# A change to a kernel

A Trainium2 kernel in raw Bass. Each change is traced through the code before it is run; then its result is given, and at the end why.

## The inputs

The reference program's inputs, by name, type and shape:

~~~text
x: float32 [16, 128, 128]
fside_Bx1x1024x16_0: float32 [16, 1, 128, 16]
cond_1024: float32 [16, 128]
L0_cond_W: float32 [128, 128]
L0_cond_fc_bias: float32 [128]
L0_ffn_W1: float32 [512, 128]
L0_ffn_b1: float32 [512]
L0_ffn_W2: float32 [128, 512]
L0_ffn_b2: float32 [128]
L1_cond_Wxz: float32 [128, 128]
L1_cond_bxz: float32 [128]
L1_cond_Whz: float32 [128, 128]
L1_cond_bhz: float32 [128]
L1_cond_Wxr: float32 [128, 128]
L1_cond_bxr: float32 [128]
L1_cond_Whr: float32 [128, 128]
L1_cond_bhr: float32 [128]
L1_cond_Wxh: float32 [128, 128]
L1_cond_bxh: float32 [128]
L1_cond_Whh: float32 [128, 128]
L1_cond_bhh: float32 [128]
L1_cond_Whq: float32 [128, 128]
L1_cond_bhq: float32 [128]
L1_ffn_router_w: float32 [32, 128]
L1_ffn_router_b: float32 [32]
L1_ffn_weights1: float32 [32, 128, 32]
L1_ffn_bias1: float32 [32, 32]
L1_ffn_weights2: float32 [32, 32, 128]
L1_ffn_bias2: float32 [32, 128]
~~~

## The kernel

This version passes the check below. Lines that stand in the diff are not repeated here, as marked.

~~~python
from contextlib import ExitStack
import numpy as np
import concourse.bass as bass
from concourse import mybir
F32 = mybir.dt.float32
BF16 = mybir.dt.bfloat16
F16 = mybir.dt.float16
U32 = mybir.dt.uint32
ALU = mybir.AluOpType
ACT = mybir.ActivationFunctionType
AX = mybir.AxisListType
B, T, C = 16, 128, 128
R = 16
FF = 4 * C
NF = FF // C
E, HE = 32, 32
NE = E * HE // 128
STEPS = 16
K = T // STEPS
N = STEPS * B
EPS = 1e-5
LOW_RANK_SCALE = 1.0 / (C * R)
OFF = 1e30
V_FC, V_COND, V_B1, V_B2, V_BHQ, V_E1 = 0, 1, 1 + B, 1 + B + NF, 2 + B + NF, 3 + B + NF
NV = V_E1 + NE
WXR, WXZ, WXH, WHR, WHZ, WHH, WHQ = range(7)
GATES = 3
def cols(k, n=N):
    return slice(k * n, (k + 1) * n) if isinstance(k, int) else bass.ds(k * n, n)
def build(nc, xT, vT, early, vectors, ffn, gru, gate_bias, consts, expand, router,
          w1, w2, bias2, outT):
    ctx = ExitStack()
    with ctx:
        def sb(name, shape, dt=F32):
            return ctx.enter_context(nc.sbuf_tensor(name, shape, dt))
        def bank(name):
            return ctx.enter_context(nc.psum_tensor(name, [128, 512], F32))
        def sem(name):
            return ctx.enter_context(nc.semaphore(name))
        x_sb = sb("x_sb", [128, B, T])
        v_sb = sb("v_sb", [R, B, C])
        wt_sb = sb("wt_sb", [128, C])
        vec = sb("vec", [128, NV])
        ffn_sb = sb("ffn_sb", [128, 2, FF])
        gru_sb = sb("gru_sb", [128, 7, C])
        gb_sb = sb("gb_sb", [3, 2, GATES, C])
        const_sb = sb("const_sb", [128, 128 + 96 + 3])
        expand_sb = sb("expand_sb", [E, NE * 128])
        router_sb = sb("router_sb", [128, 2, E])
        w1_sb = sb("w1_sb", [128, NE * 128])
        w2_sb = sb("w2_sb", [128, NE, C])
        b2_sb = sb("b2_sb", [96, C])
        weff = sb("weff", [128, B, C])
# ... lines 54 to 74 stand in the diff
        b2part = sb("b2part", [96, 3, C], BF16)
# ... lines 76 to 84 stand in the diff
        pen = sb("pen", [128, 2, 96], BF16)
        penT = sb("penT", [E, N], BF16)
        maskT = sb("maskT", [96, N], BF16)
        res = sb("res", [128, 2, N])
        r_sb = sb("r_sb", [128, 2, B])
        z_sb = sb("z_sb", [128, 2, B])
        cand = sb("cand", [128, 2, B])
        keep = sb("keep", [128, 2, B])
        rh = sb("rh", [128, 2, B])
        zh = sb("zh", [128, 2, B])
        m = sb("m", [128, 2, B])
        rh_p = sb("rh_p", [128, 2, 2, B], F16)
        zh_p = sb("zh_p", [128, 2, 2, B], F16)
        m_p = sb("m_p", [128, 2, 2, B], F16)
        R_bank = [bank("R0"), bank("R1")]
        ZH_bank = [bank("ZH0"), bank("ZH1")]
        F_bank = [bank("F0"), bank("F1")]
        O_bank = bank("O")
        L_bank = bank("L")
        maskT_ps = L_bank[:, 320:320 + N // 2].bitcast(BF16)
        x_in = [sem(f"x_in{i}") for i in range(4)]
        v_in, early_in, vec_in, ffn_in, gru_in = (sem(n) for n in
            ("v_in", "early_in", "vec_in", "ffn_in", "gru_in"))
        gb_in, const_in, expand_in, router_in, w1_in, w2_in, b2_in = (sem(n) for n in
            ("gb_in", "const_in", "expand_in", "router_in", "w1_in", "w2_in", "b2_in"))
        ones_set = sem("ones_set")
        vv_mm, weff_made, pre_mm, pre_made, g_made = (sem(n) for n in
            ("vv_mm", "weff_made", "pre_mm", "pre_made", "g_made"))
        bias_made, asum_made, gamma_mm, thr_step, below_made, wq_made = (sem(n) for n in
            ("bias_made", "asum_made", "gamma_mm", "thr_step", "below_made", "wq_made"))
        gb_step, b2_step, ident_made, expand_made = (sem(n) for n in
            ("gb_step", "b2_step", "ident_made", "expand_made"))
        ffn_hid_mm, ffn_relu, ffn_out_mm, x1_made = (sem(n) for n in
            ("ffn_hid_mm", "ffn_relu", "ffn_out_mm", "x1_made"))
        proj_mm = sem("proj_mm")
        whq_mm, y2_made, logit_mm, logits_made, top_made, idx_made, pen_made = (sem(n) for n in
            ("whq_mm", "y2_made", "logit_mm", "logits_made", "top_made", "idx_made", "pen_made"))
        turn_mm, masks_made, exp_hid_mm, exp_relu, exp_out_mm, res_made, out_sent = (sem(n) for n in
            ("turn_mm", "masks_made", "exp_hid_mm", "exp_relu", "exp_out_mm", "res_made", "out_sent"))
        r_mm, z_mm, cand_mm = sem("r_mm"), sem("z_mm"), sem("cand_mm")
        r_made, z_made, cand_made = sem("r_made"), sem("z_made"), sem("cand_made")
        keep_made, h_made = sem("keep_made"), sem("h_made")
# ... lines 127 to 133 stand in the diff
                par, t = 1 - par, STEPS - 1
            return hist[:, par, t * B:(t + 1) * B]
        @block.sync
        def _(sp):
            sp.dma_start(v_sb[:], vT).then_inc(v_in, 16)
            for i in range(4):
                sp.dma_start(x_sb[:, 4 * i:4 * i + 4, :], xT[:, 4 * i:4 * i + 4, :]).then_inc(x_in[i], 16)
            sp.dma_start(gb_sb[:], gate_bias).then_inc(gb_in, 16)
            sp.dma_start(const_sb[:], consts).then_inc(const_in, 16)
            sp.dma_start(router_sb[:], router).then_inc(router_in, 16)
            sp.dma_start(w2_sb[:], w2).then_inc(w2_in, 16)
            sp.dma_start(b2_sb[:], bias2).then_inc(b2_in, 16)
            def store(f, par):
                sp.wait_ge(res_made, f + 1)
                sp.dma_start(outT[:, cols(f)], res[:, par, :]).then_inc(out_sent, 16)
                sp.wait_ge(out_sent, 16 * f + 16)
            for f in range(K):
                store(f, f % 2)
        @block.gpsimd
# ... lines 153 to 158 stand in the diff
            act.dma_start(vec[:], vectors).then_inc(vec_in, 16)
            act.dma_start(ffn_sb[:], ffn).then_inc(ffn_in, 16)
            act.dma_start(gru_sb[:], gru).then_inc(gru_in, 16)
            act.dma_start(expand_sb[:], expand).then_inc(expand_in, 16)
# ... lines 163 to 169 stand in the diff
                nc.scalar.activation(y_sb[:], L_bank[:, 0:N], ACT.Identity,
# ... lines 171 to 177 stand in the diff
                nc.scalar.activation(g[:].rearrange("p (t b) -> p b t", b=B)[:, 4 * i:4 * i + 4, :],
                                     pre[:, i % 2, :, :], ACT.Gelu).then_inc(g_made, 1)
            for j in range(NF):
                ffn_hidden_relu(0, j)
            def gru_chunk(k, par, experts, ffn):
                for t in range(STEPS):
                    p = t % 2
                    act.wait_ge(r_mm, k * STEPS + t + 1)
                    nc.scalar.activation(r_sb[:, p, :], R_bank[par][:, t * B:(t + 1) * B],
                                         ACT.Sigmoid).then_inc(r_made, 1)
                    act.wait_ge(z_mm, k * STEPS + t + 1)
                    nc.scalar.activation(z_sb[:, p, :], ZH_bank[par][:, t * B:(t + 1) * B],
                                         ACT.Sigmoid).then_inc(z_made, 1)
                    if experts and t == 1:
                        y_evacuate(k - 1)
                    act.wait_ge(cand_mm, k * STEPS + t + 1)
                    nc.scalar.activation(cand[:, p, :], ZH_bank[par][:, N + t * B:N + (t + 1) * B],
                                         ACT.Tanh).then_inc(cand_made, 1)
                    if ffn and t < NF:
                        ffn_hidden_relu(k + 1, t)
                    if experts and 7 <= t < 7 + NE:
                        expert_relu(k - 1, t - 7)
            gru_chunk(0, 0, False, True)
            for k in range(1, K - 1):
                gru_chunk(k, k % 2, True, True)
            gru_chunk(K - 1, (K - 1) % 2, True, False)
            y_evacuate(K - 1)
            for c in range(NE):
                expert_relu(K - 1, c)
        @block.vector
        def _(dve):
            def x1_evacuate(n):
                dve.wait_ge(ffn_out_mm, n + 1)
                nc.vector.scalar_tensor_tensor(
                    out=x1[:, cols(n)].rearrange("p (t b) -> p t b", b=B),
                    in0=O_bank[:, 0:N].rearrange("p (t b) -> p t b", b=B),
                    scalar=vec[:, V_B2:V_B2 + 1],
                    in1=x_sb[:, :, cols(n, STEPS)].rearrange("p b t -> p t b"),
                    op0=ALU.add, op1=ALU.add).then_inc(x1_made, 1)
            def logits(q):
                dve.wait_ge(logit_mm, q + 1)
                nc.vector.tensor_tensor(
                    lg[:], L_bank[:, N:N + 2 * E].rearrange("p (i e) -> p i e", i=2),
                    router_sb[:, 1:2, :].broadcast_to([128, 2, E]), ALU.add).then_inc(logits_made, 1)
            def best_logit(q):
                dve.wait_ge(logits_made, q + 1)
                for i in range(2):
                    nc.vector.max(top[:, i, :], lg[:, i, :]).then_inc(top_made, 1)
            def best_expert(q):
                dve.wait_ge(top_made, 2 * q + 2)
                for i in range(2):
                    nc.vector.max_index(idx[:, i, :], top[:, i, :], lg[:, i, :]).then_inc(idx_made, 1)
            def penalties(q):
                dve.wait_ge(idx_made, 2 * q + 2)
                for i in range(2):
                    nc.vector.tensor_scalar(pen[:, i, :], const_sb[:, 128:224], idx[:, i, 0:1], 1.0,
                                            ALU.is_equal, ALU.subtract).then_inc(pen_made, 1)
            def masks(q):
                dve.wait_ge(turn_mm, q + 1)
                nc.vector.tensor_copy(penT[:], maskT_ps[0:E, :]).then_inc(masks_made, 1)
                nc.vector.tensor_scalar(maskT[:], maskT_ps[0:96, :], 1.0, None, ALU.add).then_inc(masks_made, 1)
            def finish(f, par):
                dve.wait_ge(exp_out_mm, f * NE + NE)
                if not isinstance(f, int) or f >= 2:
                    dve.wait_ge(out_sent, f * 16 - 16)
# ... lines 243 to 248 stand in the diff
            h0 = vec[:, V_COND:V_COND + B]
            nc.vector.tensor_copy(hist[:, 1, (STEPS - 1) * B:N], h0).then_inc(h_made, 1)
            nc.vector.tensor_copy(m_p[:, 0, 0, :], h0).then_inc(m_hi, 1)
            dve.wait_ge(m_hi, 1)
            nc.vector.tensor_tensor(m_p[:, 0, 1, :], h0, m_p[:, 0, 0, :], ALU.subtract).then_inc(m_lo, 1)
            dve.wait_ge(early_in, 16)
            for i in range(4):
                dve.wait_ge(vv_mm, i + 1)
                nc.vector.scalar_tensor_tensor(
                    out=weff[:, 4 * i:4 * i + 4, :],
                    in0=[F_bank[0], F_bank[1], R_bank[0], R_bank[1]][i][:].rearrange("p (b c) -> p b c", b=4),
                    scalar=LOW_RANK_SCALE,
                    in1=wt_sb[:].rearrange("p (o c) -> p o c", o=1).broadcast_to([128, 4, C]),
                    op0=ALU.mult, op1=ALU.add).then_inc(weff_made, 1)
            dve.wait_ge(ffn_in, 16)
            nc.vector.tensor_reduce(asum[:], ffn_sb[:], AX.X, ALU.add,
                                    apply_absolute_value=True).then_inc(asum_made, 1)
            dve.wait_ge(bias_made, 1)
            for i in range(4):
                dve.wait_ge(pre_mm, i + 1)
                if i >= 2:
                    dve.wait_ge(g_made, i - 1)
                nc.vector.tensor_tensor(
                    pre[:, i % 2, :, :],
                    [ZH_bank[0], ZH_bank[1], O_bank, L_bank][i][:].rearrange("p (b t) -> p b t", b=4),
                    seq_bias[:, 4 * i:4 * i + 4].rearrange("p (b o) -> p b o", o=1).broadcast_to([128, 4, T]),
                    ALU.add).then_inc(pre_made, 1)
                if i == 0:
                    dve.wait_ge(gamma_mm, 1)
                    nc.vector.tensor_scalar(gam[:], F_bank[0][:, 0:2], 1.0 / (FF * C), EPS,
                                            ALU.mult, ALU.add).then_inc(thr_step, 1)
                    dve.wait_ge(thr_step, 1)
                    nc.vector.tensor_scalar(thr[:], gam[:], 0.5, None, ALU.mult).then_inc(thr_step, 1)
                    nc.vector.tensor_scalar(nthr[:], gam[:], -0.5, None, ALU.mult).then_inc(thr_step, 1)
                    dve.wait_ge(thr_step, 3)
                if i < 2:
                    nc.vector.tensor_scalar(below[:, i, :], ffn_sb[:, i, :], nthr[:, i:i + 1], None,
                                            ALU.is_lt).then_inc(below_made, 1)
                else:
                    dve.wait_ge(below_made, i - 1)
# ... lines 289 to 298 stand in the diff
            nc.vector.tensor_tensor(gsum[:], flat[:, 0, :], flat[:, 1, :], ALU.add).then_inc(gb_step, 1)
            dve.wait_ge(gb_step, 1)
            nc.vector.tensor_copy(gpart[:, 0, :], gsum[:]).then_inc(gb_step, 1)
            dve.wait_ge(gb_step, 2)
            nc.vector.tensor_tensor(gres[:, 0, :], gsum[:], gpart[:, 0, :], ALU.subtract).then_inc(gb_step, 1)
            dve.wait_ge(gb_step, 3)
            nc.vector.tensor_copy(gpart[:, 1, :], gres[:, 0, :]).then_inc(gb_step, 1)
            dve.wait_ge(gb_step, 4)
            nc.vector.tensor_tensor(gres[:, 1, :], gres[:, 0, :], gpart[:, 1, :], ALU.subtract).then_inc(gb_step, 1)
            dve.wait_ge(gb_step, 5)
            nc.vector.tensor_copy(gpart[:, 2, :], gres[:, 1, :]).then_inc(gb_step, 1)
            pick = const_sb[:, 224:227]
            nc.vector.tensor_scalar(gpick[:, 0, :], gpart[:, 0, :], pick[0:3, 0:1], None, ALU.mult).then_inc(gb_step, 1)
            dve.wait_ge(gb_step, 7)
            nc.vector.scalar_tensor_tensor(out=gpick[:, 1, :], in0=gpart[:, 1, :], scalar=pick[0:3, 1:2],
                                           in1=gpick[:, 0, :], op0=ALU.mult, op1=ALU.add).then_inc(gb_step, 1)
            dve.wait_ge(gb_step, 8)
# ... lines 316 to 328 stand in the diff
                    dve.wait_ge(b2_step, 1)
                    nc.vector.tensor_tensor(b2res[:, 0, :], b2_sb[:], b2part[:, 0, :], ALU.subtract).then_inc(b2_step, 1)
                if t == 8:
                    dve.wait_ge(b2_step, 2)
                    nc.vector.tensor_copy(b2part[:, 1, :], b2res[:, 0, :]).then_inc(b2_step, 1)
                if t == 9:
                    dve.wait_ge(b2_step, 3)
                    nc.vector.tensor_tensor(b2res[:, 1, :], b2res[:, 0, :], b2part[:, 1, :], ALU.subtract).then_inc(b2_step, 1)
                if t == 10:
                    dve.wait_ge(b2_step, 4)
                    nc.vector.tensor_copy(b2part[:, 2, :], b2res[:, 1, :]).then_inc(b2_step, 1)
                if t == 11:
                    dve.wait_ge(b2_step, 5)
# ... lines 342 to 348 stand in the diff
                    step = k * STEPS + t
                    dve.wait_ge(h_made, step + 1)
                    dve.wait_ge(r_made, step + 1)
                    nc.vector.tensor_tensor(rh_p[:, p, 0, :], r_sb[:, p, :], h_old, ALU.mult).then_inc(rh_hi, 1)
                    nc.vector.tensor_tensor(rh[:, p, :], r_sb[:, p, :], h_old, ALU.mult).then_inc(rh_full, 1)
                    dve.wait_ge(rh_hi, step + 1)
                    dve.wait_ge(rh_full, step + 1)
                    nc.vector.tensor_tensor(rh_p[:, p, 1, :], rh[:, p, :], rh_p[:, p, 0, :],
                                            ALU.subtract).then_inc(rh_lo, 1)
                    dve.wait_ge(z_made, step + 1)
                    nc.vector.tensor_tensor(zh_p[:, q, 0, :], z_sb[:, p, :], h_old, ALU.mult).then_inc(zh_hi, 1)
                    nc.vector.tensor_tensor(zh[:, q, :], z_sb[:, p, :], h_old, ALU.mult).then_inc(zh_full, 1)
                    nc.vector.tensor_scalar(keep[:, p, :], z_sb[:, p, :], -1.0, 1.0,
                                            ALU.mult, ALU.add).then_inc(keep_made, 1)
                    dve.wait_ge(zh_hi, step + 1)
                    dve.wait_ge(zh_full, step + 1)
                    nc.vector.tensor_tensor(zh_p[:, q, 1, :], zh[:, q, :], zh_p[:, q, 0, :],
                                            ALU.subtract).then_inc(zh_lo, 1)
                    dve.wait_ge(keep_made, step + 1)
                    dve.wait_ge(cand_made, step + 1)
                    nc.vector.tensor_tensor(m_p[:, q, 0, :], keep[:, p, :], cand[:, p, :], ALU.mult).then_inc(m_hi, 1)
                    nc.vector.tensor_tensor(m[:, q, :], keep[:, p, :], cand[:, p, :], ALU.mult).then_inc(m_full, 1)
                    dve.wait_ge(m_hi, step + 2)
                    dve.wait_ge(m_full, step + 1)
                    nc.vector.tensor_tensor(m_p[:, q, 1, :], m[:, q, :], m_p[:, q, 0, :],
                                            ALU.subtract).then_inc(m_lo, 1)
                    nc.vector.tensor_tensor(h_new, zh[:, q, :], m[:, q, :], ALU.add).then_inc(h_made, 1)
                    if first:
# ... lines 377 to 437 stand in the diff
                for i in range(2):
                    ins = nc.tensor.transpose(maskT_ps[0:96, i * 128:(i + 1) * 128], pen[:, i, :], ident[:])
                ins.then_inc(turn_mm, 1)
            def expert_hidden(q, c):
                if c == 0:
                    pe.wait_ge(masks_made, 2 * q + 2)
# ... lines 444 to 461 stand in the diff
                    ins = mm([F_bank[0], F_bank[1], R_bank[0], R_bank[1]][i][:, (b % 4) * C:(b % 4 + 1) * C],
                             v_sb[:, b, :], v_sb[:, b, :], start=True, stop=True)
                ins.then_inc(vv_mm, 1)
            for i in range(4):
                pe.wait_ge(weff_made, i + 1)
                pe.wait_ge(x_in[i], 16)
                for b in range(4 * i, 4 * i + 4):
                    ins = mm([ZH_bank[0], ZH_bank[1], O_bank, L_bank][i][:, (b % 4) * T:(b % 4 + 1) * T],
                             weff[:, b, :], x_sb[:, b, :], start=True, stop=True)
                ins.then_inc(pre_mm, 1)
                if i == 0:
# ... lines 473 to 479 stand in the diff
            ffn_hidden(0, 1)
            ffn_out(0, 0)
            ffn_hidden(0, 2)
            ffn_out(0, 1)
# ... lines 484 to 490 stand in the diff
            def gru_chunk(k, par, first, experts, ffn, fin):
                for t in range(STEPS):
                    q = t % 2
                    step = k * STEPS + t
                    at = slice(t * B, (t + 1) * B)
                    r_out, z_out = R_bank[par][:, at], ZH_bank[par][:, at]
                    if not (first and t == 0):
                        pe.wait_ge(zh_lo, step)
                        product(r_out, 0, zh_p[:, q, 0, :])
                        product(r_out, 0, zh_p[:, q, 1, :], low=True)
                    pe.wait_ge(m_hi, step + 1)
                    product(r_out, 0, m_p[:, q, 0, :])
                    if not (first and t == 0):
                        product(z_out, 1, zh_p[:, q, 0, :])
                        product(z_out, 1, zh_p[:, q, 1, :], low=True)
                    product(z_out, 1, m_p[:, q, 0, :])
                    pe.wait_ge(m_lo, step + 1)
                    product(r_out, 0, m_p[:, q, 1, :], low=True).then_inc(r_mm, 1)
# ... lines 509 to 516 stand in the diff
                        expert_hidden(k - 1, t - 7)
                    if ffn and t == 15:
                        project(k + 1, 1 - par, 2)
                    pe.wait_ge(z_made, step + 1)
                    pe.wait_ge(rh_hi, step + 1)
                    c_out = ZH_bank[par][:, N + t * B:N + (t + 1) * B]
                    product(c_out, 2, rh_p[:, q, 0, :])
                    pe.wait_ge(rh_lo, step + 1)
# ... lines 525 to 536 stand in the diff
                        project(k + 1, 1 - par, 1)
# ... lines 538 to 544 stand in the diff
                gru_chunk(k, k % 2, False, True, True, True)
            gru_chunk(K - 1, (K - 1) % 2, False, True, False, True)
            pe.wait_ge(h_made, K * STEPS + 1)
            whq(K - 1, (K - 1) % 2)
            router_logits(K - 1)
            turn_masks(K - 1)
            expert_hidden(K - 1, 0)
            expert_hidden(K - 1, 1)
            pe.wait_ge(res_made, K - 1)
            for c in range(NE):
                expert_out(K - 1, c)
                if c + 2 < NE:
                    expert_hidden(K - 1, c + 2)
def kernel(x, fside_Bx1x1024x16_0, cond_1024, L0_cond_W, L0_cond_fc_bias, L0_ffn_W1, L0_ffn_b1,
           L0_ffn_W2, L0_ffn_b2, L1_cond_Wxz, L1_cond_bxz, L1_cond_Whz, L1_cond_bhz, L1_cond_Wxr,
           L1_cond_bxr, L1_cond_Whr, L1_cond_bhr, L1_cond_Wxh, L1_cond_bxh, L1_cond_Whh, L1_cond_bhh,
           L1_cond_Whq, L1_cond_bhq, L1_ffn_router_w, L1_ffn_router_b, L1_ffn_weights1,
           L1_ffn_bias1, L1_ffn_weights2, L1_ffn_bias2):
    import concourse.bacc as bacc
    from concourse.bass_utils import run_bass_kernel_spmd
    a = np.asarray
    f32 = np.float32
    rows = [a(L0_cond_fc_bias)[None], a(cond_1024), a(L0_ffn_b1).reshape(NF, 128), a(L0_ffn_b2)[None],
            a(L1_cond_bhq)[None], a(L1_ffn_bias1).reshape(NE, 128)]
    arrays = {
        "xT": a(x).transpose(2, 0, 1),
        "vT": a(fside_Bx1x1024x16_0)[:, 0].transpose(2, 0, 1),
        "early": a(L0_cond_W).T,
        "vectors": np.concatenate(rows, 0).T,
        "ffn": np.stack([a(L0_ffn_W1).T, a(L0_ffn_W2).T.reshape(NF, 128, C).transpose(1, 0, 2).reshape(128, FF)], 1),
        "gru": np.stack([a(w).T for w in (L1_cond_Wxr, L1_cond_Wxz, L1_cond_Wxh, L1_cond_Whr,
                                          L1_cond_Whz, L1_cond_Whh, L1_cond_Whq)], 1),
        "gate_bias": np.stack([np.stack([np.stack([a(L1_cond_bxr), a(L1_cond_bxz), a(L1_cond_bxh)]),
                                         np.stack([a(L1_cond_bhr), a(L1_cond_bhz), a(L1_cond_bhh)])])] * 3),
        "consts": np.concatenate([np.eye(128, dtype=f32), np.tile(np.arange(E, dtype=f32), (128, 3)),
                                  np.eye(128, 3, dtype=f32)], 1),
        "expand": np.repeat(np.eye(E, dtype=f32), HE, axis=1),
        "router": np.stack([a(L1_ffn_router_w).T, np.stack([a(L1_ffn_router_b)] * 128)], 1),
        "w1": a(L1_ffn_weights1).transpose(1, 0, 2).reshape(C, E * HE),
        "w2": a(L1_ffn_weights2).reshape(NE, 128, C).transpose(1, 0, 2),
        "bias2": np.concatenate([a(L1_ffn_bias2)] * 3, 0),
    }
    arrays = {n: np.ascontiguousarray(v) for n, v in arrays.items()}
    nc = bacc.Bacc("TRN2", target_bir_lowering=False, num_devices=1)
    args = [nc.dram_tensor(n, v.shape, mybir.dt.from_np(v.dtype), kind="ExternalInput").ap()
            for n, v in arrays.items()]
    out = nc.dram_tensor("outT", (C, T * B), F32, kind="ExternalOutput").ap()
    build(nc, *args, out)
    r = run_bass_kernel_spmd(nc, [arrays], core_ids=[0])
    return np.ascontiguousarray(a(r.results[0]["outT"]).reshape(C, T, B).transpose(2, 1, 0))
~~~

## The check

Each version is built for the chip and then run in the instruction-level simulator with its race detector on. The run must end, and the outputs must be finite and agree with the reference within bounds. A version can fail by a data race, a semaphore race, a deadlock, NaN or inf, wrong values, a read of memory that it has not written, or a refusal by the build. The simulator fills memory that was never written with NaN and refuses most reads of bytes that still belong to an earlier tile. The race detector takes semaphore waits and drains, with what follows from them, as order. Queue order serves between TensorE's matmuls and transposes, except in the row-tile case below; on another engine it does not order a compute instruction's write after an earlier compute instruction's read, whatever the distance. It also counts as data races, when nothing orders them, two engines on one PSUM bank and 32-partition quadrant, reads included; two matmuls from different row tiles of one tiling mode into one bank and quadrant; and two Pool instructions in which different Q7 cores both read or both write the same 16 partitions, the cores being counted from each operand's start partition. A wait on an engine's compute instruction covers its earlier compute instructions. Most reads of SBUF or PSUM bytes last written under another tensor's name are refused, padding included.

## Change 1, to the kernel above

~~~diff
--- before.py
+++ after.py
@@ -54,21 +54,29 @@
         seq_bias = sb("seq_bias", [128, B])
         pre = sb("pre", [128, 2, 4, T])
         g = sb("g", [128, T * B])
+        g_hi = sb("g_hi", [128, T * B], F16)
+        g_lo = sb("g_lo", [128, T * B], F16)
         ones = sb("ones", [128, 128])
         ones3 = sb("ones3", [3, N], BF16)
         asum = sb("asum", [128, 2])
         gam = sb("gam", [128, 2])
         thr = sb("thr", [128, 2])
         nthr = sb("nthr", [128, 2])
-        below = sb("below", [128, 2, FF])
-        wq = sb("wq", [128, 2, FF])
+        below = sb("below", [128, 2, FF], F16)
+        wq = sb("wq", [128, 2, FF], F16)
         gsum = sb("gsum", [3, GATES * C])
         gres = sb("gres", [3, 2, GATES * C])
         gpart = sb("gpart", [3, 3, GATES * C], BF16)
         gpick = sb("gpick", [3, 2, GATES * C], BF16)
         gbias3 = sb("gbias3", [3, GATES * C], BF16)
-        w_hi = sb("w_hi", [128, GATES, C], F16)
-        w_lo = sb("w_lo", [128, GATES, C], F16)
+        gru_hi = sb("gru_hi", [128, WHQ, C], F16)
+        gru_lo = sb("gru_lo", [128, WHQ, C], F16)
+        w1_hi = sb("w1_hi", [128, NE * 128], F16)
+        w1_lo = sb("w1_lo", [128, NE * 128], F16)
+        w2_hi = sb("w2_hi", [128, NE, C], F16)
+        w2_lo = sb("w2_lo", [128, NE, C], F16)
+        router_hi = sb("router_hi", [128, E], F16)
+        router_lo = sb("router_lo", [128, E], F16)
         ident = sb("ident", [128, 128], BF16)
         expand_off = sb("expand_off", [E, NE * 128], BF16)
         b2res = sb("b2res", [96, 2, C])
@@ -76,9 +84,15 @@
         b2pick = sb("b2pick", [96, 2, C], BF16)
         bias2_3 = sb("bias2_3", [96, C], BF16)
         x1 = sb("x1", [128, T * B])
-        hid = sb("hid", [128, 4, N])
+        x1_hi = sb("x1_hi", [128, N], F16)
+        x1_lo = sb("x1_lo", [128, N], F16)
+        hid = sb("hid", [128, 2, N])
+        hid_hi = sb("hid_hi", [128, 4, N], F16)
+        hid_lo = sb("hid_lo", [128, 4, N], F16)
         hist = sb("hist", [128, 2, N])
         y_sb = sb("y_sb", [128, N])
+        y_hi = sb("y_hi", [128, N], F16)
+        y_lo = sb("y_lo", [128, N], F16)
         lg = sb("lg", [128, 2, E])
         top = sb("top", [128, 2, 8])
         idx = sb("idx", [128, 2, 8], U32)
@@ -127,7 +141,13 @@
         rh_full, zh_full, m_full = sem("rh_full"), sem("zh_full"), sem("m_full")
         rh_hi, zh_hi, m_hi = sem("rh_hi"), sem("zh_hi"), sem("m_hi")
         rh_lo, zh_lo, m_lo = sem("rh_lo"), sem("zh_lo"), sem("m_lo")
-        w_hi_made, w_lo_made = sem("w_hi_made"), sem("w_lo_made")
+        gru_hi_made, gru_lo_made = sem("gru_hi_made"), sem("gru_lo_made")
+        w1_hi_made, w2_hi_made, router_hi_made, w_lo_made = (sem(n) for n in
+            ("w1_hi_made", "w2_hi_made", "router_hi_made", "w_lo_made"))
+        g_hi_made, g_lo_made, x1_hi_made, x1_lo_made = (sem(n) for n in
+            ("g_hi_made", "g_lo_made", "x1_hi_made", "x1_lo_made"))
+        ffn_hi, ffn_lo, exp_hi, exp_lo, y_hi_made, y_lo_made = (sem(n) for n in
+            ("ffn_hi", "ffn_lo", "exp_hi", "exp_lo", "y_hi_made", "y_lo_made"))
         block = ctx.enter_context(nc.Block())
         def hist_col(par, t):
             if t < 0:
@@ -153,6 +173,55 @@
         def _(pool):
             nc.gpsimd.memset(ones[:], 1.0).then_inc(ones_set, 1)
             nc.gpsimd.memset(ones3[:], 1.0).then_inc(ones_set, 1)
+            def g_low(n):
+                pool.wait_ge(g_hi_made, n + 1)
+                nc.gpsimd.tensor_tensor(g_lo[:, cols(n)], g[:, cols(n)], g_hi[:, cols(n)],
+                                        ALU.subtract).then_inc(g_lo_made, 1)
+            def x1_low(n):
+                pool.wait_ge(x1_hi_made, n + 1)
+                nc.gpsimd.tensor_tensor(x1_lo[:], x1[:, cols(n)], x1_hi[:], ALU.subtract).then_inc(x1_lo_made, 1)
+            def ffn_low(n, j):
+                pool.wait_ge(ffn_hi, n * NF + j + 1)
+                nc.gpsimd.tensor_tensor(hid_lo[:, j, :], hid[:, j % 2, :], hid_hi[:, j, :],
+                                        ALU.subtract).then_inc(ffn_lo, 1)
+            def y_low(q):
+                pool.wait_ge(y_hi_made, q + 1)
+                nc.gpsimd.tensor_tensor(y_lo[:], y_sb[:], y_hi[:], ALU.subtract).then_inc(y_lo_made, 1)
+            def expert_low(q, c):
+                pool.wait_ge(exp_hi, q * NE + c + 1)
+                nc.gpsimd.tensor_tensor(hid_lo[:, c % 4, :], hid[:, c % 2, :], hid_hi[:, c % 4, :],
+                                        ALU.subtract).then_inc(exp_lo, 1)
+            g_low(1)
+            for j in range(NF):
+                ffn_low(0, j)
+            x1_low(0)
+            def chunk(k, first, experts, ffn, more_g):
+                if ffn:
+                    ffn_low(k + 1, 0)
+                if experts:
+                    y_low(k - 1)
+                if ffn:
+                    for j in range(1, NF):
+                        ffn_low(k + 1, j)
+                    x1_low(k + 1)
+                if more_g:
+                    g_low(k + 2)
+                if first:
+                    for hi_made, full, hi, lo in ((w1_hi_made, w1_sb[:], w1_hi[:], w1_lo[:]),
+                                                  (w2_hi_made, w2_sb[:], w2_hi[:], w2_lo[:]),
+                                                  (router_hi_made, router_sb[:, 0, :], router_hi[:], router_lo[:])):
+                        pool.wait_ge(hi_made, 1)
+                        nc.gpsimd.tensor_tensor(lo, full, hi, ALU.subtract).then_inc(w_lo_made, 1)
+                if experts:
+                    for c in range(NE):
+                        expert_low(k - 1, c)
+            chunk(0, True, False, True, True)
+            for k in range(1, K - 1):
+                chunk(k, False, True, True, k + 2 < K)
+            chunk(K - 1, False, True, False, False)
+            y_low(K - 1)
+            for c in range(NE):
+                expert_low(K - 1, c)
         @block.scalar
         def _(act):
             act.dma_start(wt_sb[:], early).then_inc(early_in, 16)
@@ -163,7 +232,9 @@
             act.dma_start(w1_sb[:], w1).then_inc(w1_in, 16)
             def ffn_hidden_relu(n, j):
                 act.wait_ge(ffn_hid_mm, n * NF + j + 1)
-                nc.scalar.activation(hid[:, j, :], F_bank[j % 2][:, 0:N], ACT.Relu,
+                if j >= 2:
+                    act.wait_ge(ffn_lo, n * NF + j - 1)
+                nc.scalar.activation(hid[:, j % 2, :], F_bank[j % 2][:, 0:N], ACT.Relu,
                                      bias=vec[:, V_B1 + j:V_B1 + j + 1]).then_inc(ffn_relu, 1)
             def y_evacuate(q):
                 act.wait_ge(whq_mm, q + 1)
@@ -171,7 +242,9 @@
                                      bias=vec[:, V_BHQ:V_BHQ + 1]).then_inc(y2_made, 1)
             def expert_relu(q, c):
                 act.wait_ge(exp_hid_mm, q * NE + c + 1)
-                nc.scalar.activation(hid[:, c % 4, :], F_bank[c % 2][:, 0:N], ACT.Relu,
+                if c >= 2:
+                    act.wait_ge(exp_lo, q * NE + c - 1)
+                nc.scalar.activation(hid[:, c % 2, :], F_bank[c % 2][:, 0:N], ACT.Relu,
                                      bias=vec[:, V_E1 + c:V_E1 + c + 1]).then_inc(exp_relu, 1)
             for i in range(4):
                 act.wait_ge(pre_made, i + 1)
@@ -243,6 +316,22 @@
                 nc.vector.scalar_tensor_tensor(out=res[:, par, :], in0=O_bank[:, 0:N], scalar=0.0,
                                                in1=x1[:, cols(f)], op0=ALU.max,
                                                op1=ALU.add).then_inc(res_made, 1)
+            def g_high(n):
+                nc.vector.tensor_copy(g_hi[:, cols(n)], g[:, cols(n)]).then_inc(g_hi_made, 1)
+            def x1_high(n):
+                dve.wait_ge(x1_made, n + 1)
+                nc.vector.tensor_copy(x1_hi[:], x1[:, cols(n)]).then_inc(x1_hi_made, 1)
+            def ffn_high(n, j):
+                dve.wait_ge(ffn_relu, n * NF + j + 1)
+                nc.vector.tensor_copy(hid_hi[:, j, :], hid[:, j % 2, :]).then_inc(ffn_hi, 1)
+            def y_high(q):
+                dve.wait_ge(y2_made, q + 1)
+                nc.vector.tensor_copy(y_hi[:], y_sb[:]).then_inc(y_hi_made, 1)
+            def expert_high(q, c):
+                dve.wait_ge(exp_relu, q * NE + c + 1)
+                if c >= 4:
+                    dve.wait_ge(exp_out_mm, q * NE + c - 3)
+                nc.vector.tensor_copy(hid_hi[:, c % 4, :], hid[:, c % 2, :]).then_inc(exp_hi, 1)
             dve.wait_ge(vec_in, 16)
             nc.vector.tensor_scalar(seq_bias[:], vec[:, V_COND:V_COND + B], vec[:, V_FC:V_FC + 1], None,
                                     ALU.add).then_inc(bias_made, 1)
@@ -289,10 +378,20 @@
                     nc.vector.scalar_tensor_tensor(out=wq[:, i - 2, :], in0=ffn_sb[:, i - 2, :],
                                                    scalar=thr[:, i - 2:i - 1], in1=below[:, i - 2, :],
                                                    op0=ALU.is_gt, op1=ALU.subtract).then_inc(wq_made, 1)
+            dve.wait_ge(g_made, 4)
+            g_high(0)
+            g_high(1)
+            dve.wait_ge(g_hi_made, 1)
+            nc.vector.tensor_tensor(g_lo[:, cols(0)], g[:, cols(0)], g_hi[:, cols(0)],
+                                    ALU.subtract).then_inc(g_lo_made, 1)
+            ffn_high(0, 0)
             dve.wait_ge(gru_in, 16)
-            nc.vector.tensor_copy(w_hi[:], gru_sb[:, WHR:WHR + GATES, :]).then_inc(w_hi_made, 1)
-            dve.wait_ge(w_hi_made, 1)
-            nc.vector.tensor_tensor(w_lo[:], gru_sb[:, WHR:WHR + GATES, :], w_hi[:], ALU.subtract).then_inc(w_lo_made, 1)
+            nc.vector.tensor_copy(gru_hi[:], gru_sb[:, 0:WHQ, :]).then_inc(gru_hi_made, 1)
+            ffn_high(0, 1)
+            dve.wait_ge(gru_hi_made, 1)
+            nc.vector.tensor_tensor(gru_lo[:], gru_sb[:, 0:WHQ, :], gru_hi[:], ALU.subtract).then_inc(gru_lo_made, 1)
+            ffn_high(0, 2)
+            ffn_high(0, 3)
             dve.wait_ge(gb_in, 16)
             dve.wait_ge(const_in, 16)
             flat = gb_sb[:].rearrange("p s g c -> p s (g c)")
@@ -316,13 +415,21 @@
             nc.vector.scalar_tensor_tensor(out=gbias3[:], in0=gpart[:, 2, :], scalar=pick[0:3, 2:3],
                                            in1=gpick[:, 1, :], op0=ALU.mult, op1=ALU.add).then_inc(gb_step, 1)
             x1_evacuate(0)
+            x1_high(0)
             def router_constants(t):
                 if t == 1:
                     nc.vector.tensor_copy(ident[:], const_sb[:, 0:128]).then_inc(ident_made, 1)
                 if t == 2:
                     dve.wait_ge(expand_in, 16)
                     nc.vector.tensor_scalar(expand_off[:], expand_sb[:], OFF, None, ALU.mult).then_inc(expand_made, 1)
+                if t == 3:
+                    dve.wait_ge(w1_in, 16)
+                    nc.vector.tensor_copy(w1_hi[:], w1_sb[:]).then_inc(w1_hi_made, 1)
+                if t == 4:
+                    dve.wait_ge(w2_in, 16)
+                    nc.vector.tensor_copy(w2_hi[:], w2_sb[:]).then_inc(w2_hi_made, 1)
                 if t == 6:
+                    nc.vector.tensor_copy(router_hi[:], router_sb[:, 0, :]).then_inc(router_hi_made, 1)
                     dve.wait_ge(b2_in, 16)
                     nc.vector.tensor_copy(b2part[:, 0, :], b2_sb[:]).then_inc(b2_step, 1)
                 if t == 7:
@@ -342,7 +449,7 @@
                     for i in range(3):
                         rows = slice(32 * i, 32 * i + 32)
                         nc.vector.tensor_copy(bias2_3[rows, :], b2part[rows, i, :]).then_inc(b2_step, 1)
-            def gru_chunk(k, par, first, experts, ffn, fin):
+            def gru_chunk(k, par, first, experts, ffn, fin, more_g):
                 for t in range(STEPS):
                     p, q = t % 2, (t + 1) % 2
                     h_old, h_new = hist_col(par, t - 1), hist_col(par, t)
@@ -377,61 +484,85 @@
                         router_constants(t)
                     if fin and t == 0:
                         finish(k - 2, par)
+                    if ffn and t < NF:
+                        ffn_high(k + 1, t)
                     if experts:
-                        if t == 2:
+                        if t == 1:
+                            y_high(k - 1)
+                        if t == 3:
                             logits(k - 1)
-                        if t == 3:
                             best_logit(k - 1)
                         if t == 4:
                             best_expert(k - 1)
-                        if t == 5:
                             penalties(k - 1)
                         if t == 6:
                             masks(k - 1)
+                        if 7 <= t < 7 + NE:
+                            expert_high(k - 1, t - 7)
                     if ffn and t == 5:
                         x1_evacuate(k + 1)
+                        x1_high(k + 1)
+                    if more_g and t == 6:
+                        g_high(k + 2)
             dve.wait_ge(router_in, 16)
-            gru_chunk(0, 0, True, False, True, False)
-            gru_chunk(1, 1, False, True, True, False)
+            gru_chunk(0, 0, True, False, True, False, True)
+            gru_chunk(1, 1, False, True, True, False, True)
             for k in range(2, K - 1):
-                gru_chunk(k, k % 2, False, True, True, True)
-            gru_chunk(K - 1, (K - 1) % 2, False, True, False, True)
+                gru_chunk(k, k % 2, False, True, True, True, k + 2 < K)
+            gru_chunk(K - 1, (K - 1) % 2, False, True, False, True, False)
+            y_high(K - 1)
             finish(K - 2, K % 2)
             logits(K - 1)
             best_logit(K - 1)
             best_expert(K - 1)
             penalties(K - 1)
             masks(K - 1)
+            for c in range(NE):
+                expert_high(K - 1, c)
             finish(K - 1, (K - 1) % 2)
         @block.tensor
         def _(pe):
             mm = nc.tensor.matmul
+            def three(out, w_hi, w_lo, a_hi, a_lo, start, stop, wait_lo=None):
+                mm(out, w_lo, a_hi, start=start, stop=False, skip_group_check=True)
+                mm(out, w_hi, a_hi, start=False, stop=False, skip_group_check=True)
+                if wait_lo:
+                    pe.wait_ge(*wait_lo)
+                return mm(out, w_hi, a_lo, start=False, stop=stop, skip_group_check=True)
             def ffn_hidden(n, j):
+                if j == 0:
+                    pe.wait_ge(g_hi_made, n + 1)
+                    pe.wait_ge(g_lo_made, n + 1)
                 if j >= 2:
                     pe.wait_ge(ffn_relu, n * NF + j - 1)
-                mm(F_bank[j % 2][:, 0:N], wq[:, 0, j * 128:(j + 1) * 128], g[:, cols(n)],
-                   start=True, stop=True).then_inc(ffn_hid_mm, 1)
+                w = wq[:, 0, j * 128:(j + 1) * 128]
+                mm(F_bank[j % 2][:, 0:N], w, g_hi[:, cols(n)], start=True, stop=False)
+                mm(F_bank[j % 2][:, 0:N], w, g_lo[:, cols(n)], start=False, stop=True).then_inc(ffn_hid_mm, 1)
             def ffn_out(n, j):
-                pe.wait_ge(ffn_relu, n * NF + j + 1)
-                i = mm(O_bank[:, 0:N], wq[:, 1, j * 128:(j + 1) * 128], hid[:, j, :],
-                       start=(j == 0), stop=(j == NF - 1))
+                w = wq[:, 1, j * 128:(j + 1) * 128]
+                pe.wait_ge(ffn_hi, n * NF + j + 1)
+                mm(O_bank[:, 0:N], w, hid_hi[:, j, :], start=(j == 0), stop=False)
+                pe.wait_ge(ffn_lo, n * NF + j + 1)
+                i = mm(O_bank[:, 0:N], w, hid_lo[:, j, :], start=False, stop=(j == NF - 1))
                 if j == NF - 1:
                     i.then_inc(ffn_out_mm, 1)
             def project(n, par, gate):
                 out = [R_bank[par][:, 0:N], ZH_bank[par][:, 0:N], ZH_bank[par][:, N:2 * N]][gate]
-                if gate == 0:
-                    pe.wait_ge(x1_made, n + 1)
                 mm(out, gbias3[:, gate * C:(gate + 1) * C], ones3[:], start=(gate < 2), stop=False,
                    skip_group_check=True)
-                mm(out, gru_sb[:, WXR + gate, :], x1[:, cols(n)], start=False, stop=False,
-                   skip_group_check=True)
+                if gate == 0:
+                    pe.wait_ge(x1_hi_made, n + 1)
+                three(out, gru_hi[:, WXR + gate, :], gru_lo[:, WXR + gate, :], x1_hi[:], x1_lo[:], False, False,
+                      (x1_lo_made, n + 1) if gate == 0 else None)
             def whq(q, par):
                 mm(L_bank[:, 0:N], gru_sb[:, WHQ, :], hist[:, par, :], start=True, stop=True).then_inc(whq_mm, 1)
             def router_logits(q):
-                pe.wait_ge(y2_made, q + 1)
+                pe.wait_ge(y_lo_made, q + 1)
                 for i in range(2):
-                    ins = mm(L_bank[:, N + i * E:N + (i + 1) * E], y_sb[:, i * 128:(i + 1) * 128],
-                             router_sb[:, 0, :], start=True, stop=True)
+                    out, tok = L_bank[:, N + i * E:N + (i + 1) * E], slice(i * 128, (i + 1) * 128)
+                    mm(out, y_lo[:, tok], router_hi[:], start=True, stop=False)
+                    mm(out, y_hi[:, tok], router_hi[:], start=False, stop=False)
+                    ins = mm(out, y_hi[:, tok], router_lo[:], start=False, stop=True)
                 ins.then_inc(logit_mm, 1)
             def turn_masks(q):
                 pe.wait_ge(pen_made, 2 * q + 2)
@@ -444,18 +575,19 @@
                 if c >= 2:
                     pe.wait_ge(exp_relu, q * NE + c - 1)
                 mm(F_bank[c % 2][:, 0:N], expand_off[:, c * 128:(c + 1) * 128], penT[:], start=True, stop=False)
-                mm(F_bank[c % 2][:, 0:N], w1_sb[:, c * 128:(c + 1) * 128], y_sb[:],
-                   start=False, stop=True).then_inc(exp_hid_mm, 1)
+                block_c = slice(c * 128, (c + 1) * 128)
+                three(F_bank[c % 2][:, 0:N], w1_hi[:, block_c], w1_lo[:, block_c], y_hi[:], y_lo[:],
+                      False, True).then_inc(exp_hid_mm, 1)
             def expert_out(q, c):
-                pe.wait_ge(exp_relu, q * NE + c + 1)
                 if c == 0:
                     mm(O_bank[:, 0:N], bias2_3[:], maskT[:], start=True, stop=False)
-                mm(O_bank[:, 0:N], w2_sb[:, c, :], hid[:, c % 4, :],
-                   start=False, stop=(c == NE - 1)).then_inc(exp_out_mm, 1)
+                pe.wait_ge(exp_hi, q * NE + c + 1)
+                three(O_bank[:, 0:N], w2_hi[:, c, :], w2_lo[:, c, :], hid_hi[:, c % 4, :], hid_lo[:, c % 4, :],
+                      False, c == NE - 1, (exp_lo, q * NE + c + 1)).then_inc(exp_out_mm, 1)
             def product(out, gate, part, low=False):
                 if not low:
-                    mm(out, w_lo[:, gate, :], part, start=False, stop=False, skip_group_check=True)
-                return mm(out, w_hi[:, gate, :], part, start=False, stop=low, skip_group_check=True)
+                    mm(out, gru_lo[:, WHR + gate, :], part, start=False, stop=False, skip_group_check=True)
+                return mm(out, gru_hi[:, WHR + gate, :], part, start=False, stop=low, skip_group_check=True)
             pe.wait_ge(v_in, 16)
             for i in range(4):
                 for b in range(4 * i, 4 * i + 4):
@@ -473,7 +605,6 @@
                     pe.wait_ge(asum_made, 1)
                     pe.wait_ge(ones_set, 2)
                     mm(F_bank[0][:, 0:2], ones[:], asum[:], start=True, stop=True).then_inc(gamma_mm, 1)
-            pe.wait_ge(g_made, 4)
             pe.wait_ge(wq_made, 2)
             pe.wait_ge(gru_in, 16)
             ffn_hidden(0, 0)
@@ -484,7 +615,7 @@
             ffn_hidden(0, 3)
             ffn_out(0, 2)
             ffn_out(0, 3)
-            pe.wait_ge(w_lo_made, 1)
+            pe.wait_ge(gru_lo_made, 1)
             pe.wait_ge(gb_step, 9)
             for gate in range(GATES):
                 project(0, 0, gate)
@@ -509,8 +640,8 @@
                     product(z_out, 1, m_p[:, q, 1, :], low=True).then_inc(z_mm, 1)
                     if ffn and t < NF:
                         ffn_hidden(k + 1, t)
-                    if ffn and t == 5:
-                        ffn_out(k + 1, 3)
+                    if experts and t == 3:
+                        router_logits(k - 1)
                     if experts and t == 6:
                         turn_masks(k - 1)
                     if experts and 7 <= t < 7 + NE:
@@ -525,12 +656,10 @@
                     product(c_out, 2, rh_p[:, q, 1, :], low=True).then_inc(cand_mm, 1)
                     if experts and t == 0:
                         whq(k - 1, 1 - par)
-                    if experts and t == 1:
-                        router_logits(k - 1)
-                    if fin and t == 2:
+                    if fin and t == 1:
                         pe.wait_ge(res_made, k - 1)
-                    if ffn and 2 <= t < 5:
-                        ffn_out(k + 1, t - 2)
+                    if ffn and 1 <= t < 1 + NF:
+                        ffn_out(k + 1, t - 1)
                     if ffn and t == 6:
                         project(k + 1, 1 - par, 0)
                     if ffn and t == 7:
@@ -538,7 +667,7 @@
                     if experts and 8 <= t < 8 + NE:
                         expert_out(k - 1, t - 8)
             gru_chunk(0, 0, True, False, True, False)
-            for s, n in ((router_in, 16), (ident_made, 1), (expand_made, 1), (w1_in, 16), (w2_in, 16), (b2_step, 8)):
+            for s, n in ((ident_made, 1), (expand_made, 1), (w_lo_made, 3), (b2_step, 8)):
                 pe.wait_ge(s, n)
             gru_chunk(1, 1, False, True, True, False)
             for k in range(2, K - 1):
~~~

### Trace

1. Hunks in order.
- SBUF names: F16 `g_hi`/`g_lo` added, `below`/`wq` become F16, `w_hi`/`w_lo` become `gru_hi`/`gru_lo` over six matrices. Hi/lo pairs for w1, w2, router, x1, y and hid are added; `hid` shrinks from 4 slots to 2.
- Semaphores: `gru_hi_made`, `gru_lo_made`, `g_hi_made`, `g_lo_made`, `ffn_hi`, `ffn_lo`, `exp_hi`, `exp_lo` and others; `w_lo_made` is now counted to 3.
- Pool: a new stream of subtractions making every `_lo` except `gru_lo` and the first slice of `g_lo`.
- ACT: the relus write `hid[:, j % 2]`, with waits on `ffn_lo`/`exp_lo` from index 2 on.
- DVE: helpers `g_high` to `expert_high`; a prelude that makes `g_lo` slice 0 and `gru_hi`/`gru_lo`; logits and related work moved to other steps.
- PE: `three`, split products, `g_made` wait removed, router logits at t=3, `ffn_out` at t=1 to 4, a new wait list before chunk 1.

2. Space and operands. The large SBUF tensors come to roughly 100 KiB per partition: x 8, v 8, weff 8, g 8, x1 8, the g halves 8 together, and weights of a few KiB each. That is far below 208 KiB. Every Pool operand is SBUF (`g`, `x1`, `hid`, `y_sb`, weights), so the rule that GpSimd cannot touch PSUM is kept. Each matmul has two F16 or two BF16 operands, and no free size exceeds 256 columns.

3. `hid` with two slots. ACT's `hid[:, j % 2]` for j≥2 waits `ffn_lo >= n*NF+j-1`, so the Pool subtraction of j-2 is done. That subtraction itself waited on `ffn_hi`, so the DVE copy is done too. Is j=0 or 1 covered across groups? ACT's `ffn_hid_mm` wait covers earlier PE instructions. In chunk k at t=0, `ffn_hidden(k+1,0)` follows `expert_out(k-2,7)`, whose `(exp_lo, q * NE + c + 1)` wait had seen all eight subtractions. Experts start at t=7, after `ffn_out(k+1,3)` at t=4 waited for the fourth `ffn_lo`. Slots 0 and 1 are covered by these waits.

4. `hid_hi`/`hid_lo` with four slots. For c=4, DVE waits `exp_out_mm >= q*8+1`, so `expert_out(q,0)` has read both halves of slot 0. Pool's write of `hid_lo` slot 0 follows `exp_hi`, which follows that wait. For c<4 and for ffn, the relu's matmul follows the last reading matmul in PE order. MATMULs complete in program order, as the Trainium skill's TensorE page states.

5. `x1_hi`/`x1_lo`, one slot. `x1_high(k+1)` at t=5 follows `ffn_out_mm >= k+2`. The matmul behind that count comes after `project(k, ..., 2)` at t=15 of chunk k-1, the last reader. Pool's earlier read of `x1_hi` preceded PE's `x1_lo_made` wait. `y_hi`/`y_lo` have the same chain: `whq(q)` follows `expert_hidden(q-1,7)`, and `router_logits` waited `y_lo_made`.

6. Does the Pool order cause a deadlock? In a middle chunk k it takes `ffn_low(k+1,0)` (DVE t=0), `y_low(k-1)` (t=1), `ffn_low(k+1,1..3)`, `x1_low` (t=5), `g_low(k+2)` (t=6), then the experts from t=7. That is DVE's production order except `y_low` before `ffn_low(.,1)`, both fed at t=1. At t=2 ACT needs `ffn_lo` of j=0, the first Pool instruction of the chunk. In chunk 0 the three weight subtractions come after `g_low(2)`, and PE asks `w_lo_made >= 3` only before chunk 1. In the last stage `expert_high(4)` needs `expert_out(0)`, which needs only c=0. No cycle appears.

7. PSUM. `ffn_out(k+1,0)` now starts at t=1 in `O_bank`, after `pe.wait_ge(res_made, k - 1)` at t=1; that count is reached by `finish(k-2)` at DVE t=0. `router_logits` at t=3 writes the L bank after `y_lo_made`, hence after ACT's read of it. `turn_masks` waits `pen_made`, which lies behind DVE's `logits` read. O and L accesses are ordered across engines.

8. New semaphores with more than one incrementer. `ffn_lo`, `exp_lo`, `x1_lo_made`, `y_lo_made` and `w_lo_made` are raised by Pool alone. `g_hi_made`, `ffn_hi`, `exp_hi` and the like are raised by DVE alone. `g_lo_made` has two writers. DVE's prelude has `nc.vector.tensor_tensor(g_lo[:, cols(0)], ...).then_inc(g_lo_made, 1)`; Pool's `g_low(1)` has `nc.gpsimd.tensor_tensor(g_lo[:, cols(n)], ...).then_inc(g_lo_made, 1)`.

9. Are those two ordered? DVE issues `g_high(0)` (count 1), `g_high(1)` (count 2), waits `g_hi_made >= 1`, then subtracts slice 0. Pool's first wait is `pool.wait_ge(g_hi_made, n + 1)` with n=1, that is `>= 2`, and then it subtracts slice 1. When the count reaches 2, Pool may start. The DVE subtraction comes after `g_high(1)` on its queue, and Pool does not wait for it. Nothing makes DVE wait for Pool either. The two increments, 0→1 and 1→2, can come in either order.

10. Who consumes count 1? `ffn_hidden(0, 0)` on PE runs `pe.wait_ge(g_hi_made, 1)` and `pe.wait_ge(g_lo_made, 1)`, then multiplies `g_lo[:, cols(0)]`. If Pool's increment lands first, the wait passes while DVE's write of slice 0 is outstanding, and PE reads unwritten or half-written bytes. Is there another wait closing it? Just before stand `wq_made >= 2` and `gru_in >= 16`; `wq_made` is raised by DVE before `g_high(0)`, so it says nothing of the later subtraction. The removed `g_made >= 4` would not have covered it either. `g_hi_made >= 1` covers only the first copy. No line orders it.

11. Is this only unlikely in time? The DVE subtraction over 256 columns will probably finish before Pool's, since two-input work is about twice as slow on GpSimd. The check judges by waits and not by durations, and a wait of 1 that either of two unordered increments can meet is its semaphore race. The later wait `g_lo_made >= 2` at `ffn_hidden(1,0)` needs both increments and is sound. From slice 2 on, Pool is the only incrementer.

12. Remaining places. Pool reads `router_sb` and `w1_sb` only after the DVE `_hi` semaphores, which lie behind `w1_in`, `w2_in` and `router_in`. `ones3` and `gbias3` are unchanged, and PE still waits `ones_set >= 2`. Every slice of a new name is written before its first read, apart from the slice in step 10.

13. Weighing. Buffer reuse, the order on the banks, space and progress close. The shared `g_lo_made` does not: its first wait can be met by DVE's increment for slice 0 or by Pool's for slice 1. The ambiguity holds on every schedule because no order exists between the two. The matching unordered read of `g_lo` slice 0 has the same cause, and wrong data would appear only on an unlucky schedule. The forecast is a semaphore race at `ffn_hidden(0, 0)`.

Verdict before the run: it fails with a semaphore race (chance of passing: 5 in 100).

### Result

The version failed with a semaphore race.

~~~text
SemaphoreRace: PE (I-4760) waits for semaphore $175 g_lo_made >= 1, which can be met by DVE (I-1436) (incremented it to 1) and also by Pool (I-91) (incremented it to 2): on hardware the wait may pass after either.
~~~

## Why change 1 failed

Another version passed the same check. Against the failing version (the hunks that bear on the fault; 2 others are left out):

~~~diff
--- before.py
+++ after.py
@@ -142,6 +142,7 @@
         rh_hi, zh_hi, m_hi = sem("rh_hi"), sem("zh_hi"), sem("m_hi")
         rh_lo, zh_lo, m_lo = sem("rh_lo"), sem("zh_lo"), sem("m_lo")
         gru_hi_made, gru_lo_made = sem("gru_hi_made"), sem("gru_lo_made")
+        g0_lo_made = sem("g0_lo_made")
         w1_hi_made, w2_hi_made, router_hi_made, w_lo_made = (sem(n) for n in
             ("w1_hi_made", "w2_hi_made", "router_hi_made", "w_lo_made"))
         g_hi_made, g_lo_made, x1_hi_made, x1_lo_made = (sem(n) for n in
@@ -383,7 +384,7 @@
             g_high(1)
             dve.wait_ge(g_hi_made, 1)
             nc.vector.tensor_tensor(g_lo[:, cols(0)], g[:, cols(0)], g_hi[:, cols(0)],
-                                    ALU.subtract).then_inc(g_lo_made, 1)
+                                    ALU.subtract).then_inc(g0_lo_made, 1)
             ffn_high(0, 0)
             dve.wait_ge(gru_in, 16)
             nc.vector.tensor_copy(gru_hi[:], gru_sb[:, 0:WHQ, :]).then_inc(gru_hi_made, 1)
@@ -523,16 +524,19 @@
         @block.tensor
         def _(pe):
             mm = nc.tensor.matmul
-            def three(out, w_hi, w_lo, a_hi, a_lo, start, stop, wait_lo=None):
-                mm(out, w_lo, a_hi, start=start, stop=False, skip_group_check=True)
-                mm(out, w_hi, a_hi, start=False, stop=False, skip_group_check=True)
+            def three(out, w_hi, w_lo, a_hi, a_lo, stop, wait_lo=None, shared=False):
+                mm(out, w_lo, a_hi, start=False, stop=False, skip_group_check=shared)
+                mm(out, w_hi, a_hi, start=False, stop=False, skip_group_check=shared)
                 if wait_lo:
                     pe.wait_ge(*wait_lo)
-                return mm(out, w_hi, a_lo, start=False, stop=stop, skip_group_check=True)
+                return mm(out, w_hi, a_lo, start=False, stop=stop, skip_group_check=shared)
             def ffn_hidden(n, j):
                 if j == 0:
                     pe.wait_ge(g_hi_made, n + 1)
-                    pe.wait_ge(g_lo_made, n + 1)
+                    if isinstance(n, int) and n == 0:
+                        pe.wait_ge(g0_lo_made, 1)
+                    else:
+                        pe.wait_ge(g_lo_made, n)
                 if j >= 2:
                     pe.wait_ge(ffn_relu, n * NF + j - 1)
                 w = wq[:, 0, j * 128:(j + 1) * 128]
~~~

The message names PE's `pe.wait_ge(g_lo_made, n + 1)` with n=0. Two engines raise that semaphore: DVE's prelude subtraction into `g_lo[:, cols(0)]`, and Pool's `g_low(1)` into `g_lo[:, cols(1)]`. Pool waits only for `g_hi_made >= 2`, which `g_high(1)` meets. DVE issues its slice 0 subtraction after `g_high(1)`, and neither subtraction waits for the other. Either one can take the count from 0 to 1. If Pool is first, PE passes and can multiply `g_lo[:, cols(0)]` before DVE has written it. In the run DVE came first (to 1) and Pool second (to 2), so the fault was reported on a schedule where the data was right.

The deciding rule is the check's ban on semaphore races, which the message spells out: one wait must not be satisfiable by different unordered increments.

The repair gives slice 0 its own `g0_lo_made`. PE waits for 1 on it when n is 0, and otherwise for `g_lo_made >= n`, where Pool is the only incrementer and `g_low(1)` makes 1. That is a cure, since each count now names one slice.

A chip could be harmed: the Trainium skill's big-picture page has engines meeting only through semaphores and calls unsynchronised access a real hazard. How often Pool would win there is not run.

The trace in hindsight. The forecast was right, for the right cause. Steps 8 to 10 decided it: two incrementers, no order between them, and a wait of 1 on PE.

Step 2 is false where it says "Each matmul has two F16 or two BF16 operands": `whq` still multiplies `gru_sb[:, WHQ, :]` by `hist`, both F32, and the prelude products with `v_sb`, `weff` and `ones` are F32 too. It did not bear on the result.

Recounting steps 3 to 7 gives the same waits: `ffn_out_mm >= k+2`, `exp_out_mm >= q*8+1`, `res_made` at `k-1`. The pass of the repaired version agrees with those closures in the simulator. Step 11's guess that DVE finishes first agrees with the message's counts. No second fault was named.

To carry over. When work on slices of one buffer is split between two engines, check that each semaphore they raise has a single incrementer, or that every increment a wait does not count is ordered after that wait or after the increments it counts, and that a wait's count can be met only by the slice it guards.
